# Moving the FFN gate buffer `gb` to the end of the MoE SBUF region and loading it later in the SP queue

A Trainium2 kernel in raw Bass, reviewed for correctness before it was run.

## The reference

~~~python
import numpy as np
import jax
import jax.numpy as jnp
def _softmax(x, axis=-1):
    return jax.nn.softmax(x, axis=axis)
def _gelu(x):
    return jax.nn.gelu(x, approximate=True)
def _silu(x):
    return jax.nn.silu(x)
def _sigmoid(x):
    return jax.nn.sigmoid(x)
def _layernorm(x, axis=-1, eps=1e-05):
    m = jnp.mean(x, axis=axis, keepdims=True)
    v = jnp.var(x, axis=axis, keepdims=True)
    return (x - m) / jnp.sqrt(v + eps)
def _scatter_add(tgt, idx, src, axis=0):
    return tgt.at[idx].add(src)
def _segment_sum(src, seg, n):
    return jax.ops.segment_sum(src, seg, n)
kernel_name = 'mk_adaln_d1_jaxref_r4_22f9aa'
def setup_inputs(seed: int=0):
    np.random.seed(seed)
    _w = jnp.asarray
    def _L0_attn_setup():
        import jax, jax.numpy as jnp
        import numpy as np
        EPS = 1e-06
        ROPE_BASE = 10000.0
        def rmsnorm(x, w):
            return x * jax.lax.rsqrt(jnp.mean(x * x, axis=-1, keepdims=True) + EPS) * w
        def apply_rope(x, seq_axis_len):
            hd = x.shape[-1]
            inv_freq = 1.0 / ROPE_BASE ** (jnp.arange(0, hd, 2, dtype=jnp.float32) / hd)
            ang = jnp.arange(seq_axis_len, dtype=jnp.float32)[:, None] * inv_freq[None, :]
            cos = jnp.concatenate([jnp.cos(ang), jnp.cos(ang)], axis=-1)
            sin = jnp.concatenate([jnp.sin(ang), jnp.sin(ang)], axis=-1)
            x1, x2 = (x[..., :hd // 2], x[..., hd // 2:])
            rot = jnp.concatenate([-x2, x1], axis=-1)
            return x * cos + rot * sin
        key = jax.random.key(seed)
        ks = jax.random.split(key, 9)
        B, S, D, H = (2, 512, 512, 16)
        hd = D // H
        s = 0.02
        return {'x': jax.random.normal(ks[0], (B, S, D), dtype=jnp.float32), 'Wq': jax.random.normal(ks[1], (D, D), dtype=jnp.float32) * s, 'Wk': jax.random.normal(ks[2], (hd, D), dtype=jnp.float32) * s, 'Wv': jax.random.normal(ks[3], (hd, D), dtype=jnp.float32) * s, 'Wo': jax.random.normal(ks[4], (D, D), dtype=jnp.float32) * s, 'w_pre': jnp.ones((D,), dtype=jnp.float32), 'w_qn': jnp.ones((hd,), dtype=jnp.float32), 'w_kn': jnp.ones((hd,), dtype=jnp.float32)}
    _L0_attn_in = _L0_attn_setup()
    def _L0_ffn_setup():
        import jax, jax.numpy as jnp
        import numpy as np
        from jax import lax
        E = 64
        H = 512
        I = 176
        G = 8
        TOPK_GROUP = 4
        K = 8
        B, S = (2, 512)
        N = B * S
        CAP = 2 * N * K // E
        SCALE = 2.5
        def _route(x, router_weight, e_bias):
            logits = x.astype(jnp.float32) @ router_weight.astype(jnp.float32).T
            scores = jax.nn.sigmoid(logits)
            sc = scores + e_bias
            n = x.shape[0]
            group_scores = lax.top_k(sc.reshape(n, G, E // G), 2)[0].sum(-1)
            grp_idx = lax.top_k(group_scores, TOPK_GROUP)[1]
            group_mask = jnp.zeros((n, G), jnp.float32).at[jnp.arange(n)[:, None], grp_idx].set(1.0)
            score_mask = jnp.repeat(group_mask, E // G, axis=1)
            masked = jnp.where(score_mask > 0, sc, 0.0)
            topk_idx = lax.top_k(masked, K)[1]
            topk_w = jnp.take_along_axis(scores, topk_idx, axis=1)
            topk_w = topk_w / (topk_w.sum(-1, keepdims=True) + 1e-20)
            return (topk_idx, topk_w * SCALE)
        def _moe_experts(x, topk_idx, topk_w, w_gate, w_up, w_down):
            n = x.shape[0]
            flat_e = topk_idx.reshape(-1)
            rows = jnp.repeat(jnp.arange(n), K)
            oh = jax.nn.one_hot(flat_e, E, dtype=jnp.int32)
            pos = jnp.cumsum(oh, axis=0) - oh
            pos = jnp.take_along_axis(pos, flat_e[:, None], axis=1)[:, 0]
            valid = (pos < CAP).astype(x.dtype)
            p = jnp.minimum(pos, CAP - 1)
            buf = jnp.zeros((E, CAP, H), x.dtype).at[flat_e, p].add(x[rows] * valid[:, None])
            g = jnp.einsum('ech,ehi->eci', buf, w_gate)
            u = jnp.einsum('ech,ehi->eci', buf, w_up)
            y = jnp.einsum('eci,eih->ech', jax.nn.silu(g) * u, w_down)
            y_tok = y[flat_e, p] * (topk_w.reshape(-1) * valid)[:, None]
            return jnp.zeros((n, H), x.dtype).at[rows].add(y_tok)
        def _shared_mlp(x, sh_gate, sh_up, sh_down):
            return jax.nn.silu(x @ sh_gate) * (x @ sh_up) @ sh_down
        key = jax.random.key(seed)
        ks = jax.random.split(key, 9)
        f32 = jnp.float32
        return {'hidden_states': jax.random.normal(ks[0], (B, S, H), f32), 'router_weight': jax.random.normal(ks[1], (E, H), f32) * (2.0 / H) ** 0.5, 'e_bias': jnp.zeros((E,), f32), 'w_gate': jax.random.normal(ks[2], (E, H, I), f32) * (1.0 / H) ** 0.5, 'w_up': jax.random.normal(ks[3], (E, H, I), f32) * (1.0 / H) ** 0.5, 'w_down': jax.random.normal(ks[4], (E, I, H), f32) * (1.0 / I) ** 0.5, 'sh_gate': jax.random.normal(ks[5], (H, I), f32) * (1.0 / H) ** 0.5, 'sh_up': jax.random.normal(ks[6], (H, I), f32) * (1.0 / H) ** 0.5, 'sh_down': jax.random.normal(ks[7], (I, H), f32) * (1.0 / I) ** 0.5}
    _L0_ffn_in = _L0_ffn_setup()
    _L0_c = _w((lambda *s: np.random.randn(*s).astype(np.float32) * 0.05)(2, 512))
    _L0_wmod = _w((lambda *s: np.random.randn(*s).astype(np.float32) * 0.05)(512, 6 * 512) * 512 ** (-0.5))
    _d = {'L0_attn_x': _L0_attn_in['x'], 'L0_attn_Wq': _L0_attn_in['Wq'], 'L0_attn_Wk': _L0_attn_in['Wk'], 'L0_attn_Wv': _L0_attn_in['Wv'], 'L0_attn_Wo': _L0_attn_in['Wo'], 'L0_attn_w_pre': _L0_attn_in['w_pre'], 'L0_attn_w_qn': _L0_attn_in['w_qn'], 'L0_attn_w_kn': _L0_attn_in['w_kn'], 'L0_ffn_router_weight': _L0_ffn_in['router_weight'], 'L0_ffn_e_bias': _L0_ffn_in['e_bias'], 'L0_ffn_w_gate': _L0_ffn_in['w_gate'], 'L0_ffn_w_up': _L0_ffn_in['w_up'], 'L0_ffn_w_down': _L0_ffn_in['w_down'], 'L0_ffn_sh_gate': _L0_ffn_in['sh_gate'], 'L0_ffn_sh_up': _L0_ffn_in['sh_up'], 'L0_ffn_sh_down': _L0_ffn_in['sh_down'], 'L0_c': _L0_c, 'L0_wmod': _L0_wmod}
    _x0 = _d['L0_attn_x']
    _d['L0_attn_x'] = jax.random.normal(jax.random.fold_in(jax.random.key(seed), 1), (2, 1024, 512), dtype=_x0.dtype)
    del _x0
    return _d
def reference(L0_attn_x, L0_attn_Wq, L0_attn_Wk, L0_attn_Wv, L0_attn_Wo, L0_attn_w_pre, L0_attn_w_qn, L0_attn_w_kn, L0_ffn_router_weight, L0_ffn_e_bias, L0_ffn_w_gate, L0_ffn_w_up, L0_ffn_w_down, L0_ffn_sh_gate, L0_ffn_sh_up, L0_ffn_sh_down, L0_c, L0_wmod):
    def _L0_attn_ref(x, Wq, Wk, Wv, Wo, w_pre, w_qn, w_kn):
        import jax, jax.numpy as jnp
        import numpy as np
        EPS = 1e-06
        ROPE_BASE = 10000.0
        def rmsnorm(x, w):
            return x * jax.lax.rsqrt(jnp.mean(x * x, axis=-1, keepdims=True) + EPS) * w
        def apply_rope(x, seq_axis_len):
            hd = x.shape[-1]
            inv_freq = 1.0 / ROPE_BASE ** (jnp.arange(0, hd, 2, dtype=jnp.float32) / hd)
            ang = jnp.arange(seq_axis_len, dtype=jnp.float32)[:, None] * inv_freq[None, :]
            cos = jnp.concatenate([jnp.cos(ang), jnp.cos(ang)], axis=-1)
            sin = jnp.concatenate([jnp.sin(ang), jnp.sin(ang)], axis=-1)
            x1, x2 = (x[..., :hd // 2], x[..., hd // 2:])
            rot = jnp.concatenate([-x2, x1], axis=-1)
            return x * cos + rot * sin
        B, S, D = x.shape
        H = 16
        hd = D // H
        scale = hd ** (-0.5)
        q = (x @ Wq.T).reshape(B, S, H, hd).transpose(0, 2, 1, 3)
        k = x @ Wk.T
        v = x @ Wv.T
        q = apply_rope(q, S)
        k = apply_rope(k, S)
        q = rmsnorm(q, w_qn)
        k = rmsnorm(k, w_kn)
        scores = jnp.einsum('bhqd,bkd->bhqk', q, k) * scale
        causal = jnp.tril(jnp.ones((S, S), dtype=bool))
        scores = jnp.where(causal, scores, jnp.finfo(scores.dtype).min)
        attn = jax.nn.softmax(scores, axis=-1)
        out = jnp.einsum('bhqk,bkd->bhqd', attn, v)
        out = out.transpose(0, 2, 1, 3).reshape(B, S, D)
        out = rmsnorm(out, w_pre)
        return out @ Wo.T
    def _L0_ffn_ref(hidden_states, router_weight, e_bias, w_gate, w_up, w_down, sh_gate, sh_up, sh_down):
        import jax, jax.numpy as jnp
        import numpy as np
        from jax import lax
        E = 64
        H = 512
        I = 176
        G = 8
        TOPK_GROUP = 4
        K = 8
        B, S = (2, 512)
        N = B * S
        CAP = 2 * N * K // E
        SCALE = 2.5
        def _route(x, router_weight, e_bias):
            logits = x.astype(jnp.float32) @ router_weight.astype(jnp.float32).T
            scores = jax.nn.sigmoid(logits)
            sc = scores + e_bias
            n = x.shape[0]
            group_scores = lax.top_k(sc.reshape(n, G, E // G), 2)[0].sum(-1)
            grp_idx = lax.top_k(group_scores, TOPK_GROUP)[1]
            group_mask = jnp.zeros((n, G), jnp.float32).at[jnp.arange(n)[:, None], grp_idx].set(1.0)
            score_mask = jnp.repeat(group_mask, E // G, axis=1)
            masked = jnp.where(score_mask > 0, sc, 0.0)
            topk_idx = lax.top_k(masked, K)[1]
            topk_w = jnp.take_along_axis(scores, topk_idx, axis=1)
            topk_w = topk_w / (topk_w.sum(-1, keepdims=True) + 1e-20)
            return (topk_idx, topk_w * SCALE)
        def _moe_experts(x, topk_idx, topk_w, w_gate, w_up, w_down):
            n = x.shape[0]
            flat_e = topk_idx.reshape(-1)
            rows = jnp.repeat(jnp.arange(n), K)
            oh = jax.nn.one_hot(flat_e, E, dtype=jnp.int32)
            pos = jnp.cumsum(oh, axis=0) - oh
            pos = jnp.take_along_axis(pos, flat_e[:, None], axis=1)[:, 0]
            valid = (pos < CAP).astype(x.dtype)
            p = jnp.minimum(pos, CAP - 1)
            buf = jnp.zeros((E, CAP, H), x.dtype).at[flat_e, p].add(x[rows] * valid[:, None])
            g = jnp.einsum('ech,ehi->eci', buf, w_gate)
            u = jnp.einsum('ech,ehi->eci', buf, w_up)
            y = jnp.einsum('eci,eih->ech', jax.nn.silu(g) * u, w_down)
            y_tok = y[flat_e, p] * (topk_w.reshape(-1) * valid)[:, None]
            return jnp.zeros((n, H), x.dtype).at[rows].add(y_tok)
        def _shared_mlp(x, sh_gate, sh_up, sh_down):
            return jax.nn.silu(x @ sh_gate) * (x @ sh_up) @ sh_down
        orig_shape = hidden_states.shape
        x = hidden_states.reshape(-1, H)
        topk_idx, topk_w = _route(x, router_weight, e_bias)
        moe_out = _moe_experts(x, topk_idx, topk_w.astype(x.dtype), w_gate, w_up, w_down)
        out = moe_out + _shared_mlp(x, sh_gate, sh_up, sh_down)
        return out.reshape(orig_shape)
    x = L0_attn_x
    mod = (_silu(L0_c) @ L0_wmod).reshape(L0_c.shape[0], 6, 1, -1)
    sa, ca, ga, sb, cb, gb = (mod[:, 0], mod[:, 1], mod[:, 2], mod[:, 3], mod[:, 4], mod[:, 5])
    ga = (2 * (ga >= 0) - 1) * jnp.maximum(jnp.abs(ga), 0.25)
    gb = (2 * (gb >= 0) - 1) * jnp.maximum(jnp.abs(gb), 0.25)
    h = _layernorm(x, axis=-1) * (1 + ca) + sa
    x = x + ga * _L0_attn_ref(h, L0_attn_Wq, L0_attn_Wk, L0_attn_Wv, L0_attn_Wo, L0_attn_w_pre, L0_attn_w_qn, L0_attn_w_kn)
    h = _layernorm(x, axis=-1) * (1 + cb) + sb
    x = x + gb * _L0_ffn_ref(h, L0_ffn_router_weight, L0_ffn_e_bias, L0_ffn_w_gate, L0_ffn_w_up, L0_ffn_w_down, L0_ffn_sh_gate, L0_ffn_sh_up, L0_ffn_sh_down)
    return x
_drawn_inputs = setup_inputs
def setup_inputs(seed=0):
    import zlib
    import numpy as np
    out = dict(_drawn_inputs(seed))
    spreads = {'L0_attn_w_pre': (1.0, 0.2),
     'L0_attn_w_qn': (1.0, 0.2),
     'L0_attn_w_kn': (1.0, 0.555),
     'L0_ffn_e_bias': (0.0, 0.1)}
    factors = {}
    for name, (base, spread) in spreads.items():
        noise = np.random.default_rng([zlib.crc32(name.encode()), seed]).standard_normal(out[name].shape)
        drawn = base * np.exp(spread * noise) if base else spread * noise
        out[name] = jnp.asarray(drawn.astype(out[name].dtype))
    for name, factor in factors.items():
        out[name] = (out[name] * factor).astype(out[name].dtype)
    return out
~~~

## The kernel before

This version failed with a data race:

~~~text
RaceCondition: Single-core race (core 0)
WRITE(acc_b) without proper synchronization with prior op READ(gb) which is DVE instruction #1921, but this WRITE is only synchronized with DVE instructions through #1916. The current op is SDMA packets on HWDGE queue of SP (qSPDynamicHW) engines 0,1,2,3,4,5,6,7,8,9,10,11,12,13,14,15 (#259 on engine 0).
Prior Instruction I-12055 : DVE TensorTensor wait:S[s_acc_a3]>=16 out=[dt.float32@acc_a_set+3072:[[8192, 128], [1, 1024]]] in=[dt.float32@acc_a_set+3072:[[8192, 128], [1, 1024]], dt.float32@gb_set:[[1024, 128], [0, 2], [1, 512]]] op=AluOpType.mult 
Current Instruction I-209 :  SP DMACopy out=[dt.float32@acc_b_set+3072:[[8192, 128], [512, 2], [1, 512]]] in=[dt.float32@acc_dram1_set+393216:[[512, 128], [65536, 2], [1, 512]]] queue=qSPDynamicHW mode=Copy oob_is_err=True cce_op=AluOpType.bypass single_packet=False ant_dge_precooked=True  update:S[s_acc_b3]+=16
~~~

Parts that the change does not touch are left out, as marked.

~~~python
import concourse.bass as bass
from concourse import mybir
from contextlib import ExitStack
B, S, D = 2, 1024, 512
H, HD = 16, 32
P = 128
NTOK = B * S
TPB = S // P
NT = NTOK // P
KC = D // P
GH = 4
NG = H // GH
E, EI, TOPK, GROUPS, TOPG = 64, 176, 8, 8, 4
CAP = 2 * 1024 * TOPK // E
HALVES = CAP // P
NSLOT = E * CAP
ROUTED_SCALE = 2.5
LN_EPS, RMS_EPS = 1e-5, 1e-6
EXTRA = CAP
IA = 112
IB = EI - IA
NSH = NTOK // CAP
TPF = 2
NF = NT // TPF
RING = 3
SERIAL = 4
ROUND = 6
ROUNDS = (E - 2) // ROUND
CW = 256
CT = CW // P
CPB = S // CW
NCHUNK = NTOK // CW
QK = 3 * HD + 2
RT = 4
XT = 4
NR = NT // RT
PROBS = 3
LAG = 2
OFFSET = 6
FIRST, LAST = -3, NT + 4
C_ID = 0
C_COS = P
C_SIN = C_COS + TPB * HD
C_EROW = C_SIN + TPB * HD
C_TRI = C_EROW + E
C_TRASH = C_TRI + GROUPS * GROUPS
NCONST = C_TRASH + RT * TOPK
def build_program(nc, x, c_t, wmod, wq_t, wkv_t, wo_t, w_pre, w_qn, w_kn, router_t, e_bias,
                  gate_up, w_down, sh_gate_up, sh_down, consts, masks, tokids, slot_init, out):
    f32, f32r, bf16, i32 = mybir.dt.float32, mybir.dt.float32r, mybir.dt.bfloat16, mybir.dt.int32
    ALU, ACT, AX = mybir.AluOpType, mybir.ActivationFunctionType, mybir.AxisListType
    ds = bass.ds
    h2_dram = nc.dram_tensor("h2_dram", [NTOK + EXTRA, D + E], f32).ap()
    acc_dram = [nc.dram_tensor(f"acc_dram{p}", [NTOK + EXTRA, D], f32).ap() for p in range(2)]
    rows_dram = nc.dram_tensor("rows_dram", [B, 4 * D], f32).ap()
    slot_dram = nc.dram_tensor("slot_dram", [NSLOT + RT * TOPK * P, 1], i32).ap()
    ctx = ExitStack()
    with ctx:
        def sem(name):
            return ctx.enter_context(nc.semaphore(name))
        def sb(where, name, shape, dt=f32):
            return where.enter_context(nc.sbuf_tensor(name, shape, dt))
        xres = sb(ctx, "xres", [P, NT, D])
        con = sb(ctx, "con", [P, NCONST])
        mods = sb(ctx, "mods", [P, 3, B, D])
        mcol = sb(ctx, "mcol", [P, 2, KC, B])
        ident_b = sb(ctx, "ident_b", [P, P], bf16)
        bias_b = sb(ctx, "bias_b", [P, P], bf16)
        upper_b = sb(ctx, "upper_b", [P, P], bf16)
        ones_b = sb(ctx, "ones_b", [P, P], bf16)
        ones = sb(ctx, "ones", [P, HD])
        mhalf = sb(ctx, "mhalf", [P, NT + 1])
        tokid = sb(ctx, "tokid", [P, NT], i32)
        ebias = sb(ctx, "ebias", [P, E])
        wkq = sb(ctx, "wkq", [P, HD])
        rw = sb(ctx, "rw", [P, KC, E])
        wo = sb(ctx, "wo", [P, KC, D])
        mv = sb(ctx, "mv", [P, NT, 2])
        ve = sb(ctx, "ve", [P, NT])
        rstd = sb(ctx, "rstd", [P, NT])
        att = ExitStack()
        kpad = sb(att, "kpad", [P, GH, S], f32r)
        qs = sb(att, "qs", [P, 2, H, QK])
        wq = sb(att, "wq", [P, KC, D])
        wkv = sb(att, "wkv", [P, KC, 2 * HD])
        ks = sb(att, "ks", [P, QK])
        kh4 = sb(att, "kh4", [P, GH, HD])
        qh = sb(att, "qh", [P, H, HD])
        qpT = sb(att, "qpT", [P, 2, NG, P], f32r)
        qk = sb(att, "qk", [P, H + 1, HD])
        t1 = sb(att, "t1", [P, H + 1, HD])
        t2 = sb(att, "t2", [P, H + 1, HD])
        qr = sb(att, "qr", [P, H + 1, HD])
        xn = sb(att, "xn", [P, 2, D])
        hT = sb(att, "hT", [P, 2, KC, P])
        pre = ExitStack()
        wmod_a = sb(pre, "wmod_a", [P, KC, 2 * D])
        wmod_b = sb(pre, "wmod_b", [P, KC, 4 * D])
        ct_s = sb(pre, "ct_s", [P, KC, B])
        gate_t = sb(pre, "gate_t", [B, D])
        gate_a = sb(pre, "gate_a", [B, D])
        mod_rows = sb(pre, "mod_rows", [B, 4, D])
        mask_s = sb(pre, "mask_s", [P, 2 * P])
        wqn_s = sb(pre, "wqn_s", [P, HD])
        wkn_s = sb(pre, "wkn_s", [P, HD])
        wpre = sb(pre, "wpre", [P, KC])
        silu_c = sb(pre, "silu_c", [P, KC, B])
        st = sb(pre, "st", [P, NT, 6])
        pre.close()
        qT = [sb(att, f"qT{p}", [P, H, CW], f32r) for p in range(2)]
        probs = sb(att, "probs", [P, PROBS, GH, CW])
        oT = sb(att, "oT", [P, 2, NG, CW])
        RG = RT * GROUPS
        ex = sb(att, "ex", [P, RT, E])
        score = sb(att, "score", [P, RT, E])
        biased = sb(att, "biased", [P, RT, E])
        hi4 = sb(att, "hi4", [P, RG, 4])
        lo4 = sb(att, "lo4", [P, RG, 4])
        hi2 = sb(att, "hi2", [P, RG, 2])
        lo2 = sb(att, "lo2", [P, RG, 2])
        mid2 = sb(att, "mid2", [P, RG, 2])
        hi1 = sb(att, "hi1", [P, RG])
        lo1 = sb(att, "lo1", [P, RG])
        mid1 = sb(att, "mid1", [P, RG])
        gsum = sb(att, "gsum", [P, RT, GROUPS])
        cmp_a = sb(att, "cmp_a", [P, RT, GROUPS, GROUPS])
        cmp_b = sb(att, "cmp_b", [P, RT, GROUPS, GROUPS])
        grank = sb(att, "grank", [P, RT, GROUPS])
        masked = sb(att, "masked", [P, RT, E])
        top8 = sb(att, "top8", [P, RT, TOPK])
        marked = sb(att, "marked", [P, RT, E])
        sel = sb(att, "sel", [P, RT, E])
        sel_b = sb(att, "sel_b", [P, RT, E], bf16)
        selsum = sb(att, "selsum", [P, E])
        wts = sb(att, "wts", [P, RT, E])
        wsum = sb(att, "wsum", [P, RT])
        wrec = sb(att, "wrec", [P, RT])
        key8 = sb(att, "key8", [P, RT, TOPK])
        miss8 = sb(att, "miss8", [P, RT, TOPK])
        h2 = sb(att, "h2", [P, 2, D])
        h2T = sb(att, "h2T", [P, KC, P])
        sq = sb(att, "sq", [P, H + 1, HD])
        kT = sb(att, "kT", [P, B, S], f32r)
        v_sb = sb(att, "v_sb", [P, B, TPB, HD])
        sums_s = sb(att, "sums_s", [P, 2, CW])
        scratch = sb(att, "scratch", [P, D])
        st2 = sb(att, "st2", [P, 2, 6])
        mv2 = sb(att, "mv2", [P, 2, 2])
        ve2 = sb(att, "ve2", [P, 2])
        rstd2 = sb(att, "rstd2", [P, 2])
        oms = sb(att, "oms", [P, CT])
        orstd = sb(att, "orstd", [P, 2, CT])
        ssq = sb(att, "ssq", [P, H + 1])
        ms = sb(att, "ms", [P, H + 1])
        rr = sb(att, "rr", [P, H + 1])
        nmax = sb(att, "nmax", [P, 2, H])
        seen = sb(att, "seen", [P, E])
        seen_b = sb(att, "seen_b", [P, E], bf16)
        idx8 = sb(att, "idx8", [P, RT, TOPK], i32)
        pay = sb(att, "pay", [P, RT], i32)
        att.close()
        moe = ExitStack()
        fin_a = ExitStack()
        acc_a = sb(fin_a, "acc_a", [P, NF, TPF, D])
        fin_a.close()
        sh_gu = sb(moe, "sh_gu", [P, KC, 2 * EI])
        sh_d = sb(moe, "sh_d", [IA, 2, D])
        sh_gu_hi = sb(moe, "sh_gu_hi", [P, KC, 2 * EI], f32r)
        sh_gu_lo = sb(moe, "sh_gu_lo", [P, KC, 2 * EI], f32r)
        sh_d_hi = sb(moe, "sh_d_hi", [P, 2, D], f32r)
        sh_d_lo = sb(moe, "sh_d_lo", [IA, D], f32r)
        sh_end = sb(moe, "sh_end", [P, NF * TPF * D - 3 * KC * 2 * EI - 5 * D])
        fin_b = ExitStack()
        acc_b = sb(fin_b, "acc_b", [P, NF, TPF, D])
        fin_b.close()
        xg = [sb(moe, f"xg{r}", [P, HALVES, D + E]) for r in range(RING)]
        gb = sb(moe, "gb", [P, B, D])
        x_hi = [sb(moe, f"x_hi{p}", [P, KC, CAP], f32r) for p in range(2)]
        x_lo = [sb(moe, f"x_lo{p}", [P, KC, CAP], f32r) for p in range(2)]
        gact_a = [sb(moe, f"gact_a{p}", [IA, CAP]) for p in range(2)]
        gact_b = [sb(moe, f"gact_b{p}", [IB, CAP]) for p in range(2)]
        hid = sb(moe, "hid", [IA, 2, CAP])
        hid_hi = [sb(moe, f"hid_hi{p}", [P, 2, CAP], f32r) for p in range(2)]
        hid_lo = [sb(moe, f"hid_lo{p}", [P, 2, CAP], f32r) for p in range(2)]
        y = [sb(moe, f"y{p}", [P, HALVES, D]) for p in range(2)]
        e_gu = [sb(moe, f"e_gu{p}", [P, KC, 2 * EI]) for p in range(2)]
        e_d = [sb(moe, f"e_d{p}", [IA, 2, D]) for p in range(2)]
        e_gu_hi = [sb(moe, f"e_gu_hi{p}", [P, KC, 2 * EI], f32r) for p in range(2)]
        e_gu_lo = [sb(moe, f"e_gu_lo{p}", [P, KC, 2 * EI], f32r) for p in range(2)]
        e_d_hi = [sb(moe, f"e_d_hi{p}", [P, 2, D], f32r) for p in range(2)]
        e_d_lo = [sb(moe, f"e_d_lo{p}", [IA, D], f32r) for p in range(2)]
        slots = sb(moe, "slots", [P, E * HALVES], i32)
        weight = sb(moe, "weight", [P, E * HALVES])
        moe.close()
        ps = ctx.enter_context(nc.psum_tensor("ps", [P, 8, 512], f32))
        def pair(n):
            return ps[:, 2 * n:2 * n + 2, :]
        ga, sbias, cscale = (mods[:, n, :, :] for n in range(3))
        ident = con[:, C_ID:C_ID + P]
        cos = con[:, C_COS:C_SIN].rearrange("p (t d) -> p t d", d=HD)
        sin = con[:, C_SIN:C_EROW].rearrange("p (t d) -> p t d", d=HD)
        erow = con[:, C_EROW:C_TRI]
        tri = con[:, C_TRI:C_TRASH].rearrange("p (a b) -> p a b", b=GROUPS)
        trash = con[:, C_TRASH:NCONST].rearrange("p (t j) -> p t j", j=TOPK)
        s_mod_in = sem("s_mod_in")
        s_rows_in = [sem(f"s_rows_in{k}") for k in range(2)]
        s_small = sem("s_small")
        s_x = [sem(f"s_x{b}") for b in range(B)]
        s_slot_init = sem("s_slot_init")
        s_init = sem("s_init")
        s_weights = sem("s_weights")
        s_h2_out = [sem(f"s_h2_out{p}") for p in range(2)]
        s_wts, s_wts_out = sem("s_wts"), sem("s_wts_out")
        s_slot = sem("s_slot")
        s_slots_in = sem("s_slots_in")
        s_sh_w = sem("s_sh_w")
        s_wu = [sem(f"s_wu{p}") for p in range(2)]
        s_wd = [sem(f"s_wd{p}") for p in range(2)]
        s_xg = [sem(f"s_xg{r}") for r in range(RING)]
        s_eg = [sem(f"s_eg{r}") for r in range(RING)]
        s_added = [sem(f"s_added{p}") for p in range(2)]
        s_acc_a = [sem(f"s_acc_a{c}") for c in range(NF)]
        s_acc_b = [sem(f"s_acc_b{c}") for c in range(NF)]
        s_out = sem("s_out")
        s_silu, s_mod, s_modv, s_ready = (sem(n) for n in ("s_silu", "s_mod", "s_modv", "s_ready"))
        s_zero = sem("s_zero")
        s_rows, s_rows_out, s_gates = sem("s_rows"), sem("s_rows_out"), sem("s_gates")
        (s_var, s_rstd, s_xn, s_xT, s_hT, s_q, s_qk, s_square, s_rope, s_ms, s_rr, s_parts, s_pack, s_packT, s_mm,
         s_max, s_nmax, s_st, s_qT) = (sem("s_" + n) for n in (
             "var", "rstd", "xn", "xT", "hT", "q", "qk", "square", "rope", "ms", "rr", "parts", "pack", "packT", "mm",
             "max", "nmax", "st", "qT"))
        s_sc, s_exp, s_mask, s_pv, s_on, s_div = (sem("s_" + n) for n in ("sc", "exp", "mask", "pv", "on", "div"))
        s_kv, s_kve, s_exr, s_posr = (sem("s_" + n) for n in ("kv", "kve", "exr", "posr"))
        s_gb = sem("s_gb")
        (s_oss, s_oms, s_orstd, s_at, s_atd, s_var2, s_rstd2, s_h2, s_h2t, s_h2T, s_lg, s_ex, s_sel, s_pos,
         s_pay) = (sem("s_" + n) for n in (
             "oss", "oms", "orstd", "at", "atd", "var2", "rstd2", "h2", "h2t", "h2T", "lg", "ex", "sel", "pos",
             "pay"))
        s_T, s_xa, s_xd, s_gu, s_act, s_hidden, s_hh, s_hid, s_dn, s_ya, s_yd = (sem("s_e" + n) for n in (
            "T", "xa", "xd", "gu", "act", "hidden", "hh", "hid", "dn", "ya", "yd"))
        s_guh, s_gul, s_dh, s_dl, s_shh, s_shl = (sem("s_" + n) for n in (
            "guh", "gul", "dh", "dl", "shh", "shl"))
        s_fin = sem("s_fin")
        s_yfree = sem("s_yfree")
        s_step = sem("s_step")
        def hold(eng, semaphore, value):
            eng.wait_ge(semaphore, value)
            eng.sem_inc(s_step, 1)
        def accumulator(e):
            return e % 2 if e < E - SERIAL else 1
        def adds_before(e, a):
            return sum(accumulator(k) == a for k in range(e))
        def xtile(t):
            return xres[:, t, :]
        def rows(b, tile):
            return tile[:, ds(b, 1), :].rearrange("p a n -> p (a n)")
        S_BANK, PV_BANK, Z_BANK, MAX_BANK, X_BANK, Y_BANK = 0, 2, 3, 4, 6, 7
        def pieces(i):
            return H // 2 if i < 2 else H if i < 4 else 2 * H
        def pieces_before(t):
            return sum(pieces(k % TPB) for k in range(t))
        def pieces_at(i, h):
            if i < 2:
                return [(h // 2, h, 2, 0, (i + 1) * P)] if h % 2 == 0 else []
            if i < 4:
                return [(h, h, 1, 0, (i + 1) * P)]
            return [(2 * h, h, 1, 0, 512), (2 * h + 1, h, 1, 512, (i + 1) * P)]
        def max_view(n, heads, width):
            bank = ps[:, MAX_BANK + n % 2, :].rearrange("p (a k) -> p a k", a=heads)
            return bank[:, :, 0:width]
        def keys(q):
            return CT * (q % CPB + 1)
        def steps_before(q):
            return sum(NG * keys(k) for k in range(q))
        def steps_at(m, lag=0):
            found = []
            for q in range(NCHUNK):
                start = (CT * q + CT) * H + OFFSET + lag
                for n in range(NG * keys(q)):
                    if start + n * CT * H // (NG * keys(q)) == m:
                        found.append((q, n // keys(q), n % keys(q)))
            return found
        def step_of(q, g, kt):
            return steps_before(q) + g * keys(q) + kt
        def masks_before(q, g, kt):
            return (q * NG + g) * CT + (kt - (keys(q) - CT))
        def first_query(q, kt):
            return max(0, kt - (keys(q) - CT)) * P
        def unit_bank(n):
            return ps[:, S_BANK + n % 2, :].rearrange("p (a k) -> p a k", a=2)
        SLOTTED = 16 * RT * TOPK
        ROUTE_AT = [(RT * r + 8) * H + 6 for r in range(NR)]
        FILL_AT = [(RT * r + 9) * H + 8 for r in range(NR)]
        block = ctx.enter_context(nc.Block())
        @block.sync
        def _(sp):
            sp.dma_start(ct_s[:, :, :], c_t).then_inc(s_mod_in, 16)
            wv = wmod.rearrange("(c p) n -> p c n", p=P)
            xv = x.rearrange("(t p) n -> p t n", p=P)
            sp.dma_start(wmod_a[:, :, :], wv[:, :, 0:2 * D]).then_inc(s_mod_in, 16)
            def load_x(c):
                sp.dma_start(xres[:, XT * c:XT * c + XT, :], xv[:, XT * c:XT * c + XT, :])\
                  .then_inc(s_x[c * XT // TPB], 16)
            for c in range(TPB // XT):
                load_x(c)
            sp.wait_ge(s_weights, 64)
            sp.dma_start(slot_dram[0:NSLOT, :].rearrange("(p s) c -> p (s c)", p=P), slot_init).then_inc(s_slot_init, 16)
            for c in range(TPB // XT, NT // XT):
                load_x(c)
            for k in range(2):
                cols = slice(2 * k * D, 2 * (k + 1) * D)
                sp.dma_start(wmod_b[:, :, cols], wv[:, :, 2 * D:6 * D][:, :, cols]).then_inc(s_rows_in[k], 16)
            sp.wait_ge(s_rows, 1)
            sp.dma_start(rows_dram, mod_rows[:, :, :].rearrange("b n d -> b (n d)")).then_inc(s_rows_out, 16)
            sp.wait_ge(s_rows_out, 16)
            for b in range(B):
                sp.dma_start(mods[:, :, b, :], rows_dram[b, 0:3 * D].rearrange("(n d) -> n d", d=D).unsqueeze(0)
                             .to_broadcast([P, 3, D])).then_inc(s_gates, 16)
            sp.wait_ge(s_zero, 1)
            def store_weights(r):
                sp.wait_ge(s_wts, r + 1)
                sp.dma_start(h2_dram[r * RT * P:(r + 1) * RT * P, D:D + E].rearrange("(t p) e -> p t e", p=P),
                             wts[:, :, :]).then_inc(s_wts_out, 16)
            zeros = h2[:, :, :].rearrange("p a n -> p (a n)")
            sp.dma_start(h2_dram[NTOK:NTOK + EXTRA, :].rearrange("(t p) n -> p t n", p=P),
                         zeros[:, 0:D + E].unsqueeze(1).to_broadcast([P, EXTRA // P, D + E])).then_inc(s_init, 16)
            for p in range(2):
                sp.dma_start(acc_dram[p].rearrange("(t p) n -> p t n", p=P),
                             zeros[:, 0:D].unsqueeze(1).to_broadcast([P, (NTOK + EXTRA) // P, D])).then_inc(s_init, 16)
            for t in range(NT):
                sp.wait_ge(s_h2, t + 1)
                sp.dma_start(h2_dram[t * P:(t + 1) * P, 0:D], h2[:, t % 2, :]).then_inc(s_h2_out[t % 2], 16)
                if t % RT == 0 and t:
                    store_weights(t // RT - 1)
            store_weights(NR - 1)
            sp.wait_ge(s_lg, NT)
            for b in range(B):
                sp.dma_start(gb[:, b, :], rows_dram[b, 3 * D:4 * D].unsqueeze(0).to_broadcast([P, D])).then_inc(s_gb, 16)
            sp.dma_start(sh_gu[:, :, :], sh_gate_up).then_inc(s_sh_w, 16)
            sp.dma_start(sh_d[:, 0, :], sh_down[0:IA, :]).then_inc(s_sh_w, 16)
            sp.dma_start(sh_d[0:IB, 1, :], sh_down[IA:EI, :]).then_inc(s_sh_w, 16)
            def load_up(e, p):
                sp.dma_start(e_gu[p][:, :, :], gate_up[ds(e, 1), :, :, :].rearrange("a p c n -> p (a c) n"))\
                  .then_inc(s_wu[p], 16)
            def load_down(e, p):
                sp.dma_start(e_d[p][:, 0, :], w_down[ds(e, 1), 0:IA, :].rearrange("a i n -> (a i) n"))\
                  .then_inc(s_wd[p], 16)
                sp.dma_start(e_d[p][0:IB, 1, :], w_down[ds(e, 1), IA:EI, :].rearrange("a i n -> (a i) n"))\
                  .then_inc(s_wd[p], 16)
            for p in range(2):
                sp.wait_ge(s_h2_out[p], 16 * (NT // 2))
            for n in range(NSH):
                if n >= RING:
                    sp.wait_ge(s_T, n - RING + 3)
                for h in range(HALVES):
                    sp.dma_start(xg[n % RING][:, h, 0:D], h2_dram[n * CAP + h * P:n * CAP + (h + 1) * P, 0:D])\
                      .then_inc(s_xg[n % RING], 16)
            sp.wait_ge(s_pay, NR)
            for p in range(2):
                load_up(p, p)
                load_down(p, p)
            with sp.Fori(0, E // 2 - 1) as i:
                for p in range(2):
                    e = i * 2 + p
                    sp.wait_ge(s_gul, e + 1)
                    load_up(e + 2, p)
                    sp.wait_ge(s_dl, e + 1)
                    load_down(e + 2, p)
            av = [acc_dram[p][0:NTOK, :].rearrange("(t p) n -> p t n", p=P) for p in range(2)]
            sp.wait_ge(s_added[0], 16 * HALVES * adds_before(E, 0))
            for c in range(NF):
                sp.dma_start(acc_a[:, c, :, :], av[0][:, TPF * c:TPF * c + TPF, :]).then_inc(s_acc_a[c], 16)
            sp.wait_ge(s_added[1], 16 * HALVES * adds_before(E, 1))
            for c in range(NF):
                sp.dma_start(acc_b[:, c, :, :], av[1][:, TPF * c:TPF * c + TPF, :]).then_inc(s_acc_b[c], 16)
            sp.wait_ge(s_out, 16 * NF)
        @block.gpsimd
        def _(pool):
            def inv_sqrt(dst, src, n):
                return pool.tensor_tensor(dst, src, mhalf[:, 0:n], ALU.pow)
            def fill_slots(r, k):
                if k == 0:
                    pool.wait_ge(s_pay, r + 1)
                ii, j = divmod(k, TOPK)
                pool.indirect_dma_start(
                    out=slot_dram, out_offset=bass.IndirectOffsetOnAxis(ap=idx8[:, ii, j:j + 1], axis=0),
                    in_=pay[:, ii:ii + 1], in_offset=None).then_inc(s_slot, 16)
            pool.memset(h2[:, :, :], 0.0).then_inc(s_zero, 1)
            for b in range(B):
                tiles = slice(b * TPB, (b + 1) * TPB)
                pool.wait_ge(s_var, b + 1)
                inv_sqrt(rstd[:, tiles], ve[:, tiles], TPB).then_inc(s_rstd, 1)
            pool.wait_ge(s_slot_init, 16)
            def head_rms(t):
                pool.wait_ge(s_ms, t + 1)
                inv_sqrt(rr[:, :], ms[:, :], H + 1).then_inc(s_rr, 1)
            def tile_rstd(t):
                slot = t % 2
                pool.wait_ge(s_var2, t + 1)
                inv_sqrt(rstd2[:, slot:slot + 1], ve2[:, slot:slot + 1], 1).then_inc(s_rstd2, 1)
            def causal(q, g, kt):
                n = step_of(q, g, kt)
                pool.wait_ge(s_exp, 2 * n + 2)
                at = first_query(q, kt)
                tile = probs[:, n % PROBS, :, at:at + P]
                pool.affine_select(out=tile, in_=tile, compare_op=ALU.is_ge, fill=0.0, base=0,
                                   pattern=[[0, GH], [1, P]], channel_multiplier=-1).then_inc(s_mask, 1)
            def row_rms(q):
                pool.wait_ge(s_oms, q + 1)
                inv_sqrt(orstd[:, q % 2, :], oms[:, :], CT).then_inc(s_orstd, 1)
            for t in range(FIRST, LAST + 1):
                a, odd = t - 4 - t % 2, t % 2
                for h in range(H):
                    for q, g, kt in steps_at(t * H + h):
                        if kt >= keys(q) - CT:
                            causal(q, g, kt)
                    if h == 2 and odd and 0 <= a < NT:
                        tile_rstd(a)
                    if h == 5 and 0 <= t + 1 < NT:
                        head_rms(t + 1)
                    if h == 13 and not odd and 0 <= a < NT:
                        row_rms(a // CT)
                    if h == 14 and odd and 0 <= a < NT:
                        tile_rstd(a + 1)
                    for r in range(NR - 1):
                        if 0 <= t * H + h - FILL_AT[r] < RT * TOPK:
                            fill_slots(r, t * H + h - FILL_AT[r])
            for k in range(RT * TOPK):
                fill_slots(NR - 1, k)
            pool.wait_ge(s_slot, SLOTTED * NR)
            for p in range(2):
                pool.wait_ge(s_h2_out[p], 16 * (NT // 2))
            pool.dma_start(slots[:, :], slot_dram[0:NSLOT, :].rearrange("(p s) c -> p (s c)", p=P))\
                .then_inc(s_slots_in, 16)
            pool.wait_ge(s_slots_in, 16)
            pool.wait_ge(s_wts_out, 16 * NR)
            pool.wait_ge(s_init, 48)
            def gather(e):
                r = (e + NSH) % RING
                pool.wait_ge(s_xd, e + NSH - RING + 1)
                for h in range(HALVES):
                    at = e * HALVES + h
                    pool.indirect_dma_start(
                        out=xg[r][:, h, :], out_offset=None, in_=h2_dram,
                        in_offset=bass.IndirectOffsetOnAxis(ap=slots[:, at:at + 1], axis=0)).then_inc(s_eg[r], 16)
            def add_rows(e):
                a = accumulator(e)
                if e >= 2:
                    pool.wait_ge(s_added[accumulator(e - 2)], 16 * HALVES * adds_before(e - 1, accumulator(e - 2)))
                pool.sem_inc(s_yfree, 1)
                if e and accumulator(e - 1) == a:
                    pool.wait_ge(s_added[a], 16 * HALVES * adds_before(e, a))
                pool.wait_ge(s_ya, e + NSH + 1)
                pool.wait_ge(s_yd, e + NSH + 1)
                for h in range(HALVES):
                    at = e * HALVES + h
                    pool.indirect_dma_start(
                        out=acc_dram[a], out_offset=bass.IndirectOffsetOnAxis(ap=slots[:, at:at + 1], axis=0),
                        in_=y[e % 2][:, h, :], in_offset=None, compute_op=ALU.add).then_inc(s_added[a], 16)
            for e in range(RING + 1):
                gather(e)
            for e in range(E):
                if e + RING + 1 < E:
                    gather(e + RING + 1)
                add_rows(e)
        @block.scalar
        def _(act):
            act.dma_start(con[:, :], consts).then_inc(s_small, 16)
            act.dma_start(mask_s[:, :], masks).then_inc(s_small, 16)
            act.dma_start(wpre[:, :], w_pre).then_inc(s_small, 16)
            act.dma_start(tokid[:, :], tokids).then_inc(s_small, 16)
            act.dma_start(ebias[:, :], e_bias.unsqueeze(0).to_broadcast([P, E])).then_inc(s_small, 16)
            act.dma_start(wqn_s[:, :], w_qn.unsqueeze(0).to_broadcast([P, HD])).then_inc(s_small, 16)
            act.dma_start(wkn_s[:, :], w_kn.unsqueeze(0).to_broadcast([P, HD])).then_inc(s_small, 16)
            act.dma_start(wq[:, :, :], wq_t).then_inc(s_weights, 16)
            act.dma_start(wkv[:, :, :], wkv_t).then_inc(s_weights, 16)
            act.dma_start(wo[:, :, :], wo_t).then_inc(s_weights, 16)
            act.dma_start(rw[:, :, :], router_t).then_inc(s_weights, 16)
            act.wait_ge(s_mod_in, 32)
            act.activation(silu_c[:, :, :], ct_s[:, :, :], ACT.Silu).then_inc(s_silu, 1)
            def modulate(t):
                b = t // TPB
                act.wait_ge(s_xT, t + 1)
                if t >= 2:
                    act.wait_ge(s_q, t - 1)
                for cc in range(KC):
                    last = act.activation(hT[:, t % 2, cc, :], ps[:, X_BANK, cc * P:(cc + 1) * P], ACT.Identity,
                                          bias=mcol[:, 0, cc, b:b + 1], scale=mcol[:, 1, cc, b:b + 1])
                last.then_inc(s_hT, 1)
            def key_value_out(t):
                b, i = divmod(t, TPB)
                if t:
                    act.wait_ge(s_rope, t)
                act.wait_ge(s_kv, t + 1)
                act.activation(qk[:, H, :], ps[:, X_BANK, 0:HD], ACT.Copy)
                act.activation(v_sb[:, b, i, :], ps[:, X_BANK, HD:2 * HD], ACT.Copy).then_inc(s_kve, 1)
            def query_out(t):
                act.wait_ge(s_q, t + 1)
                act.activation(qk[:, 0:H, :], ps[:, Y_BANK, :].rearrange("p (h d) -> p h d", d=HD), ACT.Copy)\
                   .then_inc(s_qk, 1)
            def squares(t):
                act.wait_ge(s_kve, t + 1)
                act.wait_ge(s_qk, t + 1)
                act.activation(sq[:, :, :], qk[:, :, :], ACT.Square).then_inc(s_square, 1)
# ... lines 505 to 940 left out
        def _(dve):
# ... lines 942 to 998 left out
            def rotate(t, n):
                i = t % TPB
                shape = [P, H + 1, half]
                if n == 0:
                    dve.drain()
                    dve.wait_ge(s_kve, t + 1)
                    dve.wait_ge(s_qk, t + 1)
                    dve.tensor_tensor(t1[:, :, :], qk[:, :, :], cos[:, i, :].unsqueeze(1).to_broadcast([P, H + 1, HD]),
                                      ALU.mult)
                elif n == 1:
                    dve.tensor_tensor(t2[:, :, 0:half], qk[:, :, half:HD],
                                      sin[:, i, 0:half].unsqueeze(1).to_broadcast(shape), ALU.mult)
                    dve.tensor_tensor(t2[:, :, half:HD], qk[:, :, 0:half],
                                      sin[:, i, half:HD].unsqueeze(1).to_broadcast(shape), ALU.mult)
                elif n == 2:
                    dve.wait_ge(s_square, t + 1)
# ... lines 1015 to 1020 left out
            def split(t, n):
                q_parts = qs[:, t % 2, :, :]
                dve.drain()
                if n == 0:
                    dve.wait_ge(s_rr, t + 1)
                    dve.tensor_tensor(t2[:, :, :], qr[:, :, :], rr[:, :].unsqueeze(2).to_broadcast([P, H + 1, HD]),
                                      ALU.mult)
                elif n == 1:
# ... lines 1029 to 1033 left out
                elif n == 2:
# ... lines 1035 to 1038 left out
                    dve.tensor_copy(ks[:, 2 * HD:3 * HD].bitcast(f32r), t1[:, H, :])
                    dve.tensor_copy(kh4[:, :, :].bitcast(f32r), t1[:, H, :].unsqueeze(1).to_broadcast([P, GH, HD]))
                else:
                    dve.tensor_tensor(q_parts[:, :, 2 * HD:3 * HD].bitcast(f32r), t2[:, 0:H, :], q_parts[:, :, 0:HD],
# ... lines 1043 to 1120 left out
            def route(r, n):
# ... lines 1122 to 1129 left out
                elif n == 2:
                    dve.tensor_tensor(biased[:, :, :], score[:, :, :], ebias[:, :].unsqueeze(1).to_broadcast(all_e), ALU.add)
                elif n == 3:
                    dve.tensor_tensor(hi4[:, :, :], v[:, :, 0:4], v[:, :, 4:8], ALU.max)
# ... lines 1134 to 1148 left out
                elif n == 9:
                    other, own = gs.unsqueeze(2).to_broadcast(grp), gs.unsqueeze(3).to_broadcast(grp)
                    dve.tensor_tensor(cmp_a[:, :, :, :], other, own, ALU.is_gt)
                    dve.tensor_tensor(cmp_b[:, :, :, :], other, own, ALU.is_equal)
                elif n == 10:
                    dve.tensor_tensor(cmp_b[:, :, :, :], cmp_b[:, :, :, :], tri.unsqueeze(1).to_broadcast(grp), ALU.mult)
                elif n == 11:
                    dve.tensor_tensor(cmp_a[:, :, :, :], cmp_a[:, :, :, :], cmp_b[:, :, :, :], ALU.add)
# ... lines 1157 to 1160 left out
                elif n == 14:
                    dve.tensor_tensor(masked[:, :, :].rearrange("p t (g m) -> p t g m", m=GROUPS),
                                      biased[:, :, :].rearrange("p t (g m) -> p t g m", m=GROUPS),
                                      grank[:, :, :].unsqueeze(3).to_broadcast(grp), ALU.mult)
                elif n == 15:
                    for ii in range(RT):
# ... lines 1167 to 1185 left out
                elif n == 22:
                    dve.scalar_tensor_tensor(wts[:, :, :], wts[:, :, :], ROUTED_SCALE,
                                             wrec[:, :].unsqueeze(2).to_broadcast(all_e), ALU.mult, ALU.mult).then_inc(s_wts, 1)
                elif n == 23:
                    dve.wait_ge(s_pos, r + 1)
# ... lines 1191 to 1197 left out
                elif n == 26:
                    dve.tensor_tensor(key[:, :, :], key[:, :, :], erow.unsqueeze(1).to_broadcast(all_e), ALU.add)
                elif n == 27:
                    dve.tensor_tensor(key[:, :, :], key[:, :, :], valid, ALU.mult)
# ... lines 1202 to 1212 left out
            COUNTED, ROUTED = 23, 31
# ... lines 1214 to 1300 left out
            def shared_out(n, p, b):
                dve.wait_ge(s_gb, 16 * B)
                dve.wait_ge(s_dn, n + 3)
                for h, done in enumerate((s_ya, s_yd)):
# ... lines 1305 to 1319 left out
            with dve.Fori(0, NSH // 2 - 1) as i:
                for p in range(2):
                    n = i * 2 + p
                    step(n, p)
                    shared_out(n, p, rows(i // (NSH // 2 // B), gb))
            up_lo(0, 0)
            step(NSH - 2, 0, 0, NSH % RING)
            shared_out(NSH - 2, 0, gb[:, B - 1, :])
            up_lo(1, 1)
            down_lo(0, 0)
            step(NSH - 1, 1, 1, (NSH + 1) % RING)
            shared_out(NSH - 1, 1, gb[:, B - 1, :])
            def weighted(e, p):
                dve.wait_ge(s_yfree, e + 1)
# ... lines 1334 to 1342 left out
            def add_gated(c, arrived, acc):
                dve.wait_ge(arrived[c], 16)
                part = acc[:, c, :, :]
                dve.tensor_tensor(part, part, gb[:, c // (NF // B), :].unsqueeze(1).to_broadcast([P, TPF, D]), ALU.mult)
                dve.drain()
                xc = xres[:, TPF * c:TPF * c + TPF, :]
# ... lines 1349 to 1385 left out
def kernel(**inputs):
# ... lines 1387 to 1416 left out
    args = [nc.dram_tensor(f"in_{n}", v.shape, mybir.dt.from_np(v.dtype), kind="ExternalInput").ap()
            for n, v in arrays.items()]
    out = nc.dram_tensor("out", (NTOK, D), mybir.dt.float32, kind="ExternalOutput").ap()
# ... lines 1420 to 1423 left out
~~~

## The change

The final accumulator buffer `acc_b` shared SBUF bytes with the FFN gate rows `gb`, which the vector engine still reads while `acc_b` is filled. The change allocates `gb` last in the MoE region, clear of both `acc_a` and `acc_b`. The new bytes belonged to attention tensors, so its two broadcast loads move behind `sp.wait_ge(s_pay, NR)`, beside the expert-weight loads that already take over old attention memory. Waits, semaphores and arithmetic are otherwise kept.

~~~diff
--- before.py
+++ after.py
@@ -173,9 +173,8 @@
         fin_b = ExitStack()
         acc_b = sb(fin_b, "acc_b", [P, NF, TPF, D])
         fin_b.close()
         xg = [sb(moe, f"xg{r}", [P, HALVES, D + E]) for r in range(RING)]
-        gb = sb(moe, "gb", [P, B, D])
         x_hi = [sb(moe, f"x_hi{p}", [P, KC, CAP], f32r) for p in range(2)]
         x_lo = [sb(moe, f"x_lo{p}", [P, KC, CAP], f32r) for p in range(2)]
         gact_a = [sb(moe, f"gact_a{p}", [IA, CAP]) for p in range(2)]
         gact_b = [sb(moe, f"gact_b{p}", [IB, CAP]) for p in range(2)]
@@ -190,8 +189,9 @@
         e_d_hi = [sb(moe, f"e_d_hi{p}", [P, 2, D], f32r) for p in range(2)]
         e_d_lo = [sb(moe, f"e_d_lo{p}", [IA, D], f32r) for p in range(2)]
         slots = sb(moe, "slots", [P, E * HALVES], i32)
         weight = sb(moe, "weight", [P, E * HALVES])
+        gb = sb(moe, "gb", [P, B, D])
         moe.close()
         ps = ctx.enter_context(nc.psum_tensor("ps", [P, 8, 512], f32))
         def pair(n):
             return ps[:, 2 * n:2 * n + 2, :]
@@ -333,10 +333,8 @@
                 if t % RT == 0 and t:
                     store_weights(t // RT - 1)
             store_weights(NR - 1)
             sp.wait_ge(s_lg, NT)
-            for b in range(B):
-                sp.dma_start(gb[:, b, :], rows_dram[b, 3 * D:4 * D].unsqueeze(0).to_broadcast([P, D])).then_inc(s_gb, 16)
             sp.dma_start(sh_gu[:, :, :], sh_gate_up).then_inc(s_sh_w, 16)
             sp.dma_start(sh_d[:, 0, :], sh_down[0:IA, :]).then_inc(s_sh_w, 16)
             sp.dma_start(sh_d[0:IB, 1, :], sh_down[IA:EI, :]).then_inc(s_sh_w, 16)
             def load_up(e, p):
@@ -355,8 +353,10 @@
                 for h in range(HALVES):
                     sp.dma_start(xg[n % RING][:, h, 0:D], h2_dram[n * CAP + h * P:n * CAP + (h + 1) * P, 0:D])\
                       .then_inc(s_xg[n % RING], 16)
             sp.wait_ge(s_pay, NR)
+            for b in range(B):
+                sp.dma_start(gb[:, b, :], rows_dram[b, 3 * D:4 * D].unsqueeze(0).to_broadcast([P, D])).then_inc(s_gb, 16)
             for p in range(2):
                 load_up(p, p)
                 load_down(p, p)
             with sp.Fori(0, E // 2 - 1) as i:
~~~

## The check

The check is the build for the chip, then a run in the instruction-level simulator with its race detector on. The run must end, and the outputs must be finite and agree with the reference within bounds. The ways it can end:

A. it passes
B. a data race: two accesses to the same memory (SBUF, PSUM or DRAM) that nothing orders, a PSUM bank conflict among them
C. a semaphore race: a wait that different increments can meet, or an increment or clear that is not ordered with a wait and can change what the wait sees
D. deadlock or hang: instructions wait on each other for ever, whether the build finds the cycle, the simulator stops, or the run times out
E. NaN or inf turns up in an output or on the way
F. wrong values: finite, but they differ from the reference by more than the check allows
G. a read of memory that was never written or still holds another tile's data, or an access out of bounds
H. the build refuses the kernel: no space, an operand or instruction that the hardware rules do not allow, or a check of the builder such as low-precision accumulation
I. the chip stops the program with an error

## The review, before the run

**Old overlap (bytes per partition, from the start of the attention/MoE region).** `acc_b` covers 32768..65536. The three `xg` tiles end at 46592, so the old `gb` lay at 46592..50688, inside chunks 3 and 4 of `acc_b`. That matches the reported race. The new `gb` starts after `weight`, at about 140800, and ends at about 144896. It is outside both accumulators, so that race is closed.

**Space.** The MoE total does not change, because the same tensors are only reordered. It stays below the attention region's roughly 151.8 KB. Safe.

**What else `acc_b` now covers.** It overlaps `x_hi`, `x_lo`, `gact_a` and the first half of `gact_b[0]`. Their last uses precede the last expert's `y`. The SP queue waits for `s_added[1]`, which Pool raises only after `s_ya` and `s_yd`. Safe.

**New neighbours of `gb`.** It takes bytes of `kT` and the start of `v_sb`. `sp.wait_ge(s_lg, NT)` already puts the last score and PV matmuls before the load. Safe, and the later `s_pay` wait is not needed for it.

**Other shifted tensors.** Everything from `x_hi` to `weight` moves down 4096 bytes. `e_d_hi[0]` now touches the tail of `wts`, which a store reads. Only Pool waits for the full count of `s_wts_out`, so the order likely comes through the expert gathers. The writer is not shown; this is a small doubt, and it comes late in the run.

**Order of the `gb` load: the place that deserves the least trust.** The loads used to be issued before the shared-expert loop. They now follow all eight trips of `for n in range(NSH)` (`NSH = 2048/256 = 8`). From `n = 3` that loop executes `sp.wait_ge(s_T, n - RING + 3)`, so the last trip needs `s_T >= 7`. The offset looks like two early increments, the same as in `dve.wait_ge(s_dn, n + 3)`. On that reading, trip 7 reuses the slot of chunk 4 and needs chunk 4's transposes finished. If `s_T` has no offset, it needs chunk 6's.

The consumer is much earlier. DVE runs `step(n, p)` and then `shared_out(n, p, ...)`, whose first line is `dve.wait_ge(s_gb, 16 * B)`. So `shared_out(0)` needs `s_gb = 32` before DVE can start `step(1)`.

How far can PE run while DVE stands there? The call `step(NSH - 2, 0, 0, NSH % RING)` shows that step `n` handles chunk `n + 2`. DVE has therefore prepared chunks 0, 1 and 2 and the hidden values of chunks 0 and 1. Chunk 2's hidden values belong to `step(1)`, and chunk 1's down matmul likely waits for `shared_out(0)`. `x_hi` and `x_lo` have two buffers, and PSUM has four bank pairs for transposes, gate/up and down outputs. With a two-chunk lead, the transposes of chunk 4 come in PE order after the down matmul of chunk 1.

The circle is:
- SP waits for `s_T` at trip 6 or 7 at the latest.
- PE waits for DVE's `step(1)`.
- DVE waits for `s_gb` in `shared_out(0)`.
- The `s_gb` increments come from DMAs behind SP's wait.

The expert-weight loads are safe in that same place, because they are first needed only after `step(5)`. `gb` is needed six chunks earlier.

The PE body is not shown. An escape would need PE to transpose chunk 4 before chunk 1's down matmul, with a second transpose bank pair. The two-chunk lead makes that unlikely.

**Semaphore totals.** `s_gb` still receives 2 × 16 = 32 against a wait of 32. The count is right; only its position is wrong.

**Numerics, shapes, uninitialised reads.** The `gb` shape and source are unchanged, and `rows_dram` is written before `s_rows_out` is waited on. No new fault.

A load ordered just after `s_lg`, as before, would suit the new address too.

Chances: A 4%, B 4%, C 1%, D 88%, E 0.5%, F 1%, G 0.5%, H 0.5%, I 0.5%.

Forecast: D.

## The result

The version deadlocked.

~~~text
DeadlockException: Deadlock detected!
simulate(): machine quiescent with 8 timeline(s) still parked — deadlock:
  core 0 I-11596: parked on SemWait { wait: SyncWait { sync_type: semaphore, id: 182, ant_name: Some("s_gb"), wait_mode: sem_ge_imm, wait_value: Some(32), wait_reg: None }, receive_overhead_ns: 11 }
  core 0 I-136: parked on SemWait { wait: SyncWait { sync_type: semaphore, id: 198, ant_name: Some("s_eT"), wait_mode: sem_ge_imm, wait_value: Some(7), wait_reg: None }, receive_overhead_ns: 0 }
  core 0 I-3543: parked on SemWait { wait: SyncWait { sync_type: semaphore, id: 203, ant_name: Some("s_ehidden"), wait_mode: sem_ge_reg, wait_value: None, wait_reg: Some("Activation_tmp_3519") }, receive_overhead_ns: 8 }
  core 0 I-3544: parked on DeviceAcquire { device: Engine { engine: Activation, component: WAIT_STAGE }, role: OTHER, parts: DeviceParts { mask: 65535, mode: 0 } }
  core 0 I-3545: parked on DeviceAcquire { device: Engine { engine: Activation, component: WAIT_STAGE }, role: OTHER, parts: DeviceParts { mask: 65535, mode: 0 } }
  core 0 I-3546: parked on DeviceAcquire { device: Engine { engine: Activation, component: WAIT_STAGE }, role: OTHER, parts: DeviceParts { mask: 65535, mode: 0 } }
  core 0 I-8264: parked on SemWait { wait: SyncWait { sync_type: semaphore, id: 207, ant_name: Some("s_eya"), wait_mode: sem_ge_imm, wait_value: Some(1), wait_reg: None }, receive_overhead_ns: 12 }
  core 0 I-828: parked on SemWait { wait: SyncWait { sync_type: semaphore, id: 200, ant_name: Some("s_exd"), wait_mode: sem_ge_imm, wait_value: Some(6), wait_reg: None }, receive_overhead_ns: 8 }
  Core 0: SP waits for PE, PE waits for ACT, ACT waits for DVE, DVE waits for SP.
  The program has branches, so an instruction said to be still to come may never run.
  Core 0: SP is stuck at I-136 (DMACopy, kernel.py:354): s_eT (Sem198) is 6 and must be >= 7. PE I-8324 (Matmult, kernel.py:869) would add 1, but comes 56 instructions after I-8264, where PE is stuck; 13 more instructions would add to it.
  Core 0: PE is stuck at I-8264 (EventSemaphore, just before kernel.py:903): s_eya (Sem207) is 0 and must be >= 1. ACT I-3655 (Activation, kernel.py:645) would add 1, but comes 61 instructions after I-3543, where ACT is stuck; 7 more instructions would add to it.
  Core 0: ACT is stuck at I-3543 (Activation, kernel.py:607): s_ehidden (Sem203) is 4 and must be >= 5. DVE I-11586 (TensorTensor, kernel.py:1275) adds 1 on each pass of its loop, and DVE is stuck in that loop at I-11596; 12 more instructions would add to it.
[cut]
~~~

## The repair

A later version passed the same check. Against the failing version:

~~~diff
--- before.py
+++ after.py
@@ -342,26 +342,27 @@
                   .then_inc(s_wu[p], 16)
             def load_down(e, p):
                 sp.dma_start(e_d[p][:, 0, :], w_down[ds(e, 1), 0:IA, :].rearrange("a i n -> (a i) n"))\
                   .then_inc(s_wd[p], 16)
                 sp.dma_start(e_d[p][0:IB, 1, :], w_down[ds(e, 1), IA:EI, :].rearrange("a i n -> (a i) n"))\
                   .then_inc(s_wd[p], 16)
             for p in range(2):
                 sp.wait_ge(s_h2_out[p], 16 * (NT // 2))
             for n in range(NSH):
+                if n == RING:
+                    sp.wait_ge(s_pay, NR)
+                    for b in range(B):
+                        sp.dma_start(gb[:, b, :], rows_dram[b, 3 * D:4 * D].unsqueeze(0).to_broadcast([P, D])).then_inc(s_gb, 16)
                 if n >= RING:
                     sp.wait_ge(s_T, n - RING + 3)
                 for h in range(HALVES):
                     sp.dma_start(xg[n % RING][:, h, 0:D], h2_dram[n * CAP + h * P:n * CAP + (h + 1) * P, 0:D])\
                       .then_inc(s_xg[n % RING], 16)
-            sp.wait_ge(s_pay, NR)
-            for b in range(B):
-                sp.dma_start(gb[:, b, :], rows_dram[b, 3 * D:4 * D].unsqueeze(0).to_broadcast([P, D])).then_inc(s_gb, 16)
             for p in range(2):
                 load_up(p, p)
                 load_down(p, p)
             with sp.Fori(0, E // 2 - 1) as i:
                 for p in range(2):
                     e = i * 2 + p
                     sp.wait_ge(s_gul, e + 1)
                     load_up(e + 2, p)
                     sp.wait_ge(s_dl, e + 1)
~~~

## Which parts matter

Each of these was run through the same check:

- only the part of the repair at lines 351 to 351 (from `if n >= RING:`) of the failing version: failed with a data race ("RaceCondition: Single-core race (core 0) / WRITE(gb) without proper synchronization with prior op READ(gb) which is DVE instruction #1224, but this WRITE is only synchronized with DVE instructions through #1220. The current op is SDMA packets on HWDGE queue of SP (qSPDynamicHW) engines 0,1,2,3,4,5,6,7,8,9,10,11,12,13,14,15 (#56 on engine 0). / Prior Instruction I-11645 : DVE TensorTensor out=[dt.float32@y1_set+512:[[1024, 128], [1, 512]]] in=[dt.float32@ps_set+3584:[[4096, 128], [1, 512]], dt.float32@gb_set:R[DVE_tmp_11607][[1024, 128], [1, 512]]] op=Alu")
- only the part of the repair at lines 356 to 358 (from `sp.wait_ge(s_pay, NR)`) of the failing version: deadlocked, as before

## Why

The allocation move is sound, and the fault lies in where the two `gb` loads went. They were issued before the shared-expert load loop. The change puts them after it, behind `sp.wait_ge(s_pay, NR)`.

**Code order on each engine**
- **SP:** the loop `for n in range(NSH)` has 8 trips. From `n = 3` each trip runs `sp.wait_ge(s_T, n - RING + 3)`, so trip 7 needs 7 - 3 + 3 = 7. The only increments of `s_gb` come after the loop.
- **DVE:** `step(0)` runs first, then `shared_out(0)`, whose first line is `dve.wait_ge(s_gb, 16 * B)`, that is 32. Everything of `step(1)` comes after it. No load of `gb` has been issued, so the first call of `shared_out` is the one that stops.
- **ACT:** it stands at I-3543, where `s_ehidden` is 4 and must reach 5. Its next addition to `s_eya` is 61 instructions later.
- **PE:** it stands at I-8264, where `s_eya` is 0 and must reach 1. The matmul that would raise `s_eT` to 7 is 56 instructions later.

Each holder's increment therefore stands behind its own wait. In the circle that the tool prints, SP at trip 7 waits for PE, PE for ACT, ACT for DVE, and DVE for the loads behind SP's wait. The tool prints the same circle. Pool's wait for `s_exd` of 6 is `gather(0)` (0 + 8 - 3 + 1); it is a victim.

`s_eya` may have a shorter route. `shared_out` enumerates `(s_ya, s_yd)`, and `add_rows` waits for `e + NSH + 1`, which suggests that DVE itself raises `s_ya` once per shared chunk. That increment would also sit behind the `s_gb` wait, so the circle closes either way. The lines that would confirm it are left out.

**The repair.** It puts the `s_pay` wait and both loads at `n == RING`, ahead of the first `s_T` wait, and deletes the late copies. SP then issues the loads before it depends on PE's progress through the shared chunks. DVE gets its 32 and the chain runs on. This cures the fault, because the source of `s_gb` no longer depends on its own consumer.

Both parts are needed:
- **The insertion alone** loads `gb` twice. The run got past the old stop and ended in a race: the second load overwrites `gb` while DVE `TensorTensor` reads of it are not ordered before that write.
- **The deletion alone** leaves no increment of `s_gb` anywhere, and the run deadlocked.

The repair leaves the allocation of `gb` after `weight` as it was. The later version passes with it, so the new address neither caused the deadlock nor brought back the `acc_b` race.

**Not settled.** No run shows whether the `s_pay` wait is needed at the new place. SP had passed trip 6's wait for 6 with no `gb` load issued, so loads anywhere before trip 7's wait should break this circle (not run). Loads right after the `s_lg` wait were also not run with the new address.

## On a chip

Yes, it would hang on a chip. The order of waits and increments is in the program, and the Trainium skill's page "DMA: Bandwidth & Descriptors" says that a DMA's semaphore wait is done on the issuing sequencer, so loads behind a stuck wait are never issued. The skill's "Debugging Trainium Hangs" page names unsatisfiable semaphore waits as a usual cause of kernel hangs; no chip run is shown.

## The review in hindsight

The review was right. The deciding step was to place the loads after "all eight trips" of SP's loop and set against that a consumer in DVE's first trip: "`shared_out(0)` needs `s_gb = 32` before DVE can start `step(1)`." It read the `+ 3` as an offset of two and so tied trip 7 to chunk 4; the tool shows SP stopped with `s_eT` at 6 against 7, which fits.

The middle of the circle differs from the one that the tool prints. The review wrote "PE waits for DVE's `step(1)`" as one direct edge. The tool shows PE stopped on `s_eya`, and the circle it prints puts ACT, stopped on `s_ehidden`, between PE and DVE; a direct increment of `s_eya` in DVE's `shared_out(0)` remains possible. The PE body and the later part of ACT's are left out, so that edge could only be inferred, and the review marked it so.

Its closing remark that a load just after `s_lg` would suit the new address is not tested by any run; the passing version uses `s_pay` at `n == RING`.

Its small doubt about `e_d_hi[0]` over `wts` is answered by the passing version, which keeps that layout.

## What to carry to other kernels

When a DMA is moved later in an engine's queue, list every wait it now stands behind, and ask of each whether its increment can come before the consumer of that DMA has run. Work out the last trip's wait value of any loop that is crossed; here the waits were for 3 to 7, and 3 to 6 were met while 7 was not. The totals of `s_gb` were right before and after, so counting alone does not find such a fault. When a load is moved, delete the old copy in the same edit: a second load into a buffer being read was a race in the run above.
